# A change to a kernel

A Trainium2 kernel in raw Bass. Each change is traced through the code before it is run; then its result is given, and at the end why.

## The inputs

From the reference program:

~~~python
kernel_name = 'mk_gnn_resnorm_d1_gnn_r8_fce729'
_drawn_inputs = setup_inputs
def setup_inputs(seed: int=0):
    np.random.seed(seed)
    _w = jnp.asarray
    def _rec_inputs():
        import jax
        import jax.numpy as jnp
        _gk = jax.random.key(seed)
        x = -8.776e-05 + 1 * jax.random.normal(jax.random.fold_in(_gk, 1), (6250, 512), jnp.float32)
        _s = jax.random.randint(jax.random.fold_in(_gk, 2), (50000,), 0, 6250, jnp.int32)
        _d = jax.random.randint(jax.random.fold_in(_gk, 3), (50000,), 0, 6250, jnp.int32)
        _loop = jnp.arange(6250, dtype=jnp.int32)
        src = jnp.concatenate([_s, _d, _loop])
        dst = jnp.concatenate([_d, _s, _loop])
        _o = jnp.argsort(dst, stable=True)
        src = src[_o]
        dst = dst[_o]
        return (x, src, dst)
    x, src, dst = _rec_inputs()
    def _L0_gnn_setup():
        import jax, jax.numpy as jnp
        import numpy as np
        N_NODES = 1250
        N_EDGES = 20000
        D_IN = 512
        D_HID = 512
        D_OUT = 512
        def _gcn_norm(edge_index, n_nodes):
            loop = jnp.arange(n_nodes, dtype=edge_index.dtype)
            src = jnp.concatenate([edge_index[0], loop])
            dst = jnp.concatenate([edge_index[1], loop])
            deg = jax.ops.segment_sum(jnp.ones_like(dst, dtype=jnp.float32), dst, num_segments=n_nodes)
            dinv = jnp.where(deg > 0, jax.lax.rsqrt(jnp.maximum(deg, 1.0)), 0.0)
            norm = dinv[src] * dinv[dst]
            return (src, dst, norm)
        def _gcn_conv(x, W, b, src, dst, norm, n_nodes):
            xw = x @ W
            msg = xw[src] * norm[:, None]
            out = jax.ops.segment_sum(msg, dst, num_segments=n_nodes)
            return out + b
        key = jax.random.key(seed)
        ks = jax.random.split(key, 8)
        x = jax.random.normal(ks[0], (N_NODES, D_IN), dtype=jnp.float32)
        edge_index = jax.random.randint(ks[1], (2, N_EDGES), 0, N_NODES, dtype=jnp.int64)
        def glorot(k, fan_in, fan_out):
            s = jnp.sqrt(6.0 / (fan_in + fan_out))
            return jax.random.uniform(k, (fan_in, fan_out), dtype=jnp.float32, minval=-s, maxval=s)
        W1 = glorot(ks[2], D_IN, D_HID)
        W2 = glorot(ks[3], D_HID, D_OUT)
        W3 = glorot(ks[4], D_OUT, D_OUT)
        b1 = jnp.zeros((D_HID,), jnp.float32)
        b2 = jnp.zeros((D_OUT,), jnp.float32)
        b3 = jnp.zeros((D_OUT,), jnp.float32)
        return {'x': x, 'edge_index': edge_index, 'W1': W1, 'b1': b1, 'W2': W2, 'b2': b2, 'W3': W3, 'b3': b3}
    _L0_gnn_all = _L0_gnn_setup()
    _L0_gnn_in = {k: v for k, v in _L0_gnn_all.items() if k in ('W1', 'b1', 'W2', 'b2', 'W3', 'b3')}
    del _L0_gnn_all
    return {'x': x, 'src': src, 'dst': dst, 'L0_gnn_W1': _L0_gnn_in['W1'], 'L0_gnn_b1': _L0_gnn_in['b1'], 'L0_gnn_W2': _L0_gnn_in['W2'], 'L0_gnn_b2': _L0_gnn_in['b2'], 'L0_gnn_W3': _L0_gnn_in['W3'], 'L0_gnn_b3': _L0_gnn_in['b3']}
def setup_inputs(seed=0):
    import zlib
    import numpy as np
    out = dict(_drawn_inputs(seed))
    spreads = {'L0_gnn_b1': (0.0, 0.1), 'L0_gnn_b2': (0.0, 0.1), 'L0_gnn_b3': (0.0, 0.1)}
    factors = {}
    for name, (base, spread) in spreads.items():
        noise = np.random.default_rng([zlib.crc32(name.encode()), seed]).standard_normal(out[name].shape)
        drawn = base * np.exp(spread * noise) if base else spread * noise
        out[name] = jnp.asarray(drawn.astype(out[name].dtype))
    for name, factor in factors.items():
        out[name] = (out[name] * factor).astype(out[name].dtype)
    return out
~~~

## The kernel

This version passes the check below. Parts that the changes do not touch are left out, as marked.

~~~python
from contextlib import ExitStack
import concourse.bass as bass
from concourse import mybir
F32 = mybir.dt.float32
I32 = mybir.dt.int32
F32R = mybir.dt.float32r
BF16 = mybir.dt.bfloat16
U8 = mybir.dt.uint8
ALU = mybir.AluOpType
ACT = mybir.ActivationFunctionType
AX = mybir.AxisListType
P = 128
EPS = 1e-5
LAYERS = 3
# ... lines 15 to 19 left out
CPG = CPW * CPQ
RING_QUADS = 5
STORE_QUADS = 7
DENSE = 17
# ... lines 24 to 31 left out
BLOCK = 4
# ... lines 33 to 45 left out
def gcn_three_layers_resnorm(nc, x, src, dst, W1, b1, W2, b2, W3, b3, out):
    N, D = x.shape
# ... lines 48 to 50 left out
    LAST = N - (TILES - 1) * P
    LIST_STEPS = -(-E // (P * CPS))
# ... lines 53 to 58 left out
    TAIL_ROWS = FULL_ROWS - FULL_BLOCKS * P
    TAIL_EDGES = E - FULL_ROWS * P
    X_BATCH = 4
    LAST_WHOLE = LAST - LAST % 16
    LAST_PARTS = [(0, LAST_WHOLE), (LAST_WHOLE, LAST - LAST_WHOLE)]
# ... lines 64 to 69 stand in the diff
    CPB = GPB * LPG
    MIDS = 2 * P // LOW
    EDGES = E - N
    USED = -(-EDGES // P)
    GROUPS = -(-USED // CPG)
# ... lines 75 to 77 left out
    DENSE_GROUPS, EARLY_GROUPS = dense_groups(DENSE), dense_groups(EARLY_DENSE)
# ... lines 79 to 84 left out
    GROUP = [(layer, own) for layer in range(LAYERS) for own in range(FIRST[layer], GROUPS)]
# ... lines 86 to 88 left out
    GROUP_AT = [sum(layer < l for layer, own in GROUP) for l in range(LAYERS + 1)]
    QUAD_AT = [sum(GROUP[g][0] < l for g, a in QUAD) for l in range(LAYERS + 1)]
    QUADS_TO = [sum(h <= g for h, a in QUAD) for g in range(ALL_GROUPS)]
    LAYER_QUADS = [QUAD_AT[l + 1] - QUAD_AT[l] for l in range(LAYERS)]
    DENSE_QUADS = LAYER_QUADS[1]
    BLOCKS = (TILES - 1) // BLOCK + 1
    UNITS = BLOCKS * DENSE
    WINDOWS = DENSE * P // WINDOW
# ... lines 97 to 111 left out
    UNITS_TO = [0, DENSE_QUADS - 6, DENSE_QUADS - 24]
    LAST_TO = DENSE_QUADS - 3
    RING = STORE_QUADS * CPQ
    LOOP_TILES = TILES - 2
# ... lines 116 to 121 left out
    def unit_quads(layer):
        last = DENSE if layer == LAYERS - 1 else 0
        inner = UNITS - DENSE - last
        return ([-1] * DENSE + [UNITS_FROM + (UNITS_TO[layer] - UNITS_FROM) * k // inner for k in range(inner)]
                + [UNITS_TO[layer] + (LAST_TO - UNITS_TO[layer]) * k // DENSE for k in range(last)])
    UNIT_QUAD = [unit_quads(layer) for layer in range(LAYERS)]
    def load_quads(quads):
        at = [-1] * (BLOCK + 1)
        for b in range(2, BLOCKS):
            free = max(0, quads[(b - 1) * DENSE - 1] + 1)
            at += [free + (quads[b * DENSE] - 3 - free) * k // BLOCK for k in range(BLOCK)]
        return at
# ... lines 134 to 152 left out
    def finish_quads(layer):
        if layer > 0:
            sparse = [(first_quad(layer, LAST_GROUP[t] + 1), 0, t) for t in range(DENSE, LOOP_TILES)]
            return sorted(sparse + [(UNIT_QUAD[layer][UNITS - DENSE + t] + 1, 1, t) for t in range(DENSE)])
        ready = sorted([(first_quad(0, LAST_GROUP[t] + 1) + 2, 0, t) for t in range(EARLY_DENSE, LOOP_TILES)]
                       + [(UNIT0_QUAD[UNITS0 - EARLY_DENSE + t] + 3, 1, t) for t in range(EARLY_DENSE)])
        found, at = [], -2
        for q, late, t in ready:
            at = max(q, at + 2)
            found.append((at, late, t))
        return sorted(found)
    FINISH = [finish_quads(layer) for layer in range(LAYERS)]
    TURN_OF = [{t: k for k, (q, late, t) in enumerate(finish)} for finish in FINISH]
    def finished_at(layer, q):
        return [t for at, late, t in FINISH[layer] if at == q]
# ... lines 168 to 196 left out
    assert all(sorted(t for q, late, t in finish) == list(range(LOOP_TILES)) for finish in FINISH)
    assert all(LAST_GROUP[t] + 1 < GROUPS for t in range(LOOP_TILES)) and window_quad(WINDOWS - 1) < LAYER_QUADS[0] - 1
    assert all(q < LAYER_QUADS[layer] for layer in range(LAYERS) for q, late, t in FINISH[layer]) and EARLY[0] >= DENSE
    assert all(abs(a[0] - b[0]) > 1 for a, b in zip(FINISH[0], FINISH[0][1:])) and len(pair_of(0)) == PAIR and Y0_SLOTS == 2 * PAIR
# ... lines 201 to 205 left out
    y_dram = [nc.dram_tensor(f"y{l}_dram", [TILES * P, D], F32, kind="Internal").ap() for l in range(LAYERS)]
    with ExitStack() as ctx:
        def sb(name, shape, dt):
            return ctx.enter_context(nc.sbuf_tensor(name, shape, dt))
        def sem(name):
            return ctx.enter_context(nc.semaphore(name))
        acc = sb("acc", [P, (TILES + 1) * D], F32)
        kept = sb("kept", [P, 2, COLS], I32)
        src_idx = kept[:, 0, :]
        lo_f = kept[:, 1, :].bitcast(F32)
        idx_stage = sb("idx_stage", [P, CPS], I32)
        mask = sb("mask", [P, 2, GROUPS], F32)
        own_slot = sb("own_slot", [P, 1], F32)
        group_tile = sb("group_tile", [1, GROUPS], I32)
        mask0 = sb("mask0", [P, 2, BOUNDARY], F32)
        first_tiles = sb("first_tiles", [1, BOUNDARY], F32)
        h_sb = sb("h_sb", [P, D], F32)
        ident = sb("ident", [P, P], F32)
        ones = sb("ones", [P, P], F32)
        place_iota = sb("place_iota", [P, P], F32)
        tile_iota = sb("tile_iota", [P, TILES], F32)
        own_place = sb("own_place", [P, 1], F32)
        own_share = sb("own_share", [P, 1], F32)
        own_next = sb("own_next", [P, 1], F32)
        own_room = sb("own_room", [P, 1], F32)
        line_at = sb("line_at", [P, LINE_BLOCKS, PAIRS], F32)
        near_at = sb("near_at", [P, SHARE // NEAR], F32)
        share = sb("share", [P, 4], F32)
        line_idx = sb("line_idx", [P, LINE_BLOCKS, PAIRS], I32)
        tile_first = sb("tile_first", [P, TILES], F32)
        broken = sb("broken", [P, 13], F32)
        unordered = sb("unordered", [1, 1], I32)
# ... lines 238 to 244 stand in the diff
            row_sb = first("row_sb", [P, D], F32)
            y0_words = first("y0_words", [P, 4, D], F32)
            onehot = first("onehot", [P, STORE_QUADS, CPQ, P], F32)
            ring = first("ring", [P, RING, D], F32)
            w2_sb = first("w2_sb", [P, FB, D], F32)
            w123 = first("w123", [P, FB, D], F32)
            bias = first("bias", [P, LAYERS, D], F32)
        y_words = 2 * D
        wide0 = sb("wide0", [P, WIDE0_SLOTS, PAIR * P], F32R)
        y0_rows = sb("y0_rows", [P, 4, D], F32R)
        sb("below_dense", [P, STORE_QUADS * CPQ * P - y_words], F32)
        dense_last = sb("dense_last", [P, y_words], F32R)
        sb("ring_rows", [P, RING_QUADS * CPQ, D], F32)
        dense_first = sb("dense_first", [P, (RING - RING_QUADS * CPQ) * D], F32R)
        x_rows = sb("x_rows", [P, D], F32R)
        wide_a = sb("wide_a", [P, WIDE_SLOTS, D], F32R)
        dense_next = sb("dense_next", [P, 3 * y_words], F32R)
        above_dense = sb("above_dense", [P, D], F32R)
        assert RING - RING_QUADS * CPQ == 2 * (YSLOTS - 4) and WIDE_SLOTS == FB - 1
# ... lines 264 to 269 stand in the diff
        any_onehot = onehot[:, 0:QUADS, :, :].rearrange("p q c n -> p (q c) n")
        tmp = ring[:, 0:CPS, :].rearrange("p c d -> p (c d)")
        cut = [0]
        def carve(words):
# ... lines 274 to 296 left out
        counts_turned = h_sb[0:LIST_GROUPS, 0:2 * P]
        tile_hot = h_sb[0:LIST_GROUPS, 2 * P:2 * P + 2 * TILES].rearrange("g (k t) -> g k t", k=2)
        tile_col = h_sb[0:LIST_GROUPS, 2 * P + 2 * TILES:2 * P + 2 * TILES + 3]
# ... lines 300 to 355 left out
        y0_raw = [y0_words[:, 1, :], y0_words[:, 3, :], w2_sb[:, 2, :], w2_sb[:, 3, :]]
        a0_slots = [src_idx[:, CHUNKS:CHUNKS + PAIR * P // 4].bitcast(U8)]
        assert CHUNKS + PAIR * P // 4 <= COLS
        free_rows = y_rows[(TILES * (LAYERS - 1) - 1 - BLOCK) % YSLOTS]
        last_x = [free_rows[:, 0, :], bias[:, 2, :]]
        last_row = [row_sb, free_rows[:, 1, :]]
# ... lines 362 to 376 left out
        count_iota = row_sb[:, 0:WIDTH]
# ... lines 378 to 393 left out
        ps = ctx.enter_context(nc.psum_tensor("ps", [P, 8, 512], F32))
        ORDER_BANK, TURN_BANK, PRODUCT_BANK, DEG_BANK = 4, 4, 5, 7
        LAST_TURN_BANKS, LAST_PRODUCT_BANK = (4, 6), 2
        LIST_BANK, OWNER_BANK, HIGH_BANK = 2, 7, 0
        X_BANK, BIAS_BANK, IOTA_BANK = 4, 5, 7
# ... lines 399 to 407 left out
        x_spread = sem("x_spread")
# ... lines 409 to 466 left out
        y_ready = sem("y_ready")
        y_stored = sem("y_stored")
        y_early = sem("y_early")
        x_loaded = sem("x_loaded")
# ... lines 471 to 476 stand in the diff
        win_masks = sem("win_masks")
        win_summed = sem("win_summed")
        win_found = sem("win_found")
        win_loaded = sem("win_loaded")
# ... lines 481 to 543 left out
        def is_static(v, value):
            return isinstance(v, int) and v == value
        def node_rows(dram, t, a, rows):
            return dram[bass.ds(P * t + a, rows), :]
        def parts_of(t):
            return LAST_PARTS if is_static(t, TILES - 1) else [(0, P)]
        def parts_done(tiles):
            return 16 * (tiles + (len(LAST_PARTS) - 1 if tiles == TILES else 0))
        def tile_of(t):
            return acc[:, bass.ds(D * t, D)]
        @block.sync
        def _(sp):
# ... lines 556 to 587 left out
            for a, rows in LAST_PARTS:
# ... lines 589 to 594 left out
            def store_last_y0():
                sp.wait_ge(y0_scaled, TILES)
                sp.dma_start(node_rows(y_dram[0], TILES - 1, 0, P), acc[:, (TILES - 1) * D:TILES * D]).then_inc(y0_stored, 16)
            def store(layer, t):
                sp.wait_ge(y_ready, layer * TILES + t + 1)
                sp.dma_start(node_rows(y_dram[layer + 1], t, 0, P), acc[:, bass.ds(D * t, D)]).then_inc(y_stored, 16)
            def load_and_finish(t):
                if not is_static(t, 0):
                    sp.wait_ge(x_spread, t)
                for a, rows in parts_of(t):
                    sp.dma_start(x_sb[a:a + rows, :], node_rows(x, t, a, rows)).then_inc(x_loaded, 16)
                sp.wait_ge(o_ready, t + 1)
                for a, rows in parts_of(t):
                    sp.dma_start(node_rows(out, t, a, rows), row_sb[a:a + rows, :]).then_inc(o_stored, 16)
            def tile_work(layer, t):
                if layer < LAYERS - 1:
# ... lines 611 to 615 left out
            def load_y0(k):
# ... lines 617 to 621 left out
                sp.dma_start(y0_raw[k % Y0_SLOTS], node_rows(y_dram[0], k, 0, P)).then_inc(y0_loaded[k % Y0_SLOTS], 16)
# ... lines 623 to 656 left out
            def load_y(layer, tile):
# ... lines 658 to 660 left out
                sp.dma_start(y_rows[n % YSLOTS][:, 1, :], node_rows(y_dram[layer], source(tile), 0, P)).then_inc(y_loaded[n % YSLOTS], 16)
            def load_last_x():
                sp.wait_ge(dense_done, units_before(LAYERS - 1, BLOCKS - 1))
                sp.wait_ge(bias_spread, LAYERS - 1)
                for k in range(2):
                    t = LOOP_TILES + k
                    for a, rows in parts_of(t):
# ... lines 668 to 683 stand in the diff
                for q in range(LAYER_QUADS[0]):
                    store_a(q)
                    load_dense0(q)
                    for t in finished_at(0, q):
                        store_rows(0, t)
# ... lines 689 to 697 left out
                    sp.wait_ge(dense0_done, UNITS0)
                    load_b3()
                sp.wait_ge(y_early, 16 * BLOCK * layer)
                for k in range(1, BLOCK + 1):
                    load_y(layer, k)
# ... lines 703 to 708 stand in the diff
                for q in range(DENSE_QUADS):
                    for k in range(BLOCK + 1, TILES):
                        if LOAD_QUAD[layer][k] == q:
                            load_y(layer, k)
                    for u in range(DENSE + ASLOTS, UNITS):
                        if UNIT_QUAD[layer][u - ASLOTS] == q:
# ... lines 715 to 721 stand in the diff
                    t = LOOP_TILES + k
                    if layer < LAYERS - 1:
                        store(layer, t)
                    else:
                        sp.wait_ge(o_ready, t + 1)
                        for a, rows in parts_of(t):
                            sp.dma_start(node_rows(out, t, a, rows), last_row[k][a:a + rows, :]).then_inc(o_stored, 16)
            with order_holds(sp):
# ... lines 730 to 736 left out
                for layer in range(LAYERS):
# ... lines 738 to 746 left out
            with sp.Else():
# ... lines 748 to 754 left out
                for layer in range(LAYERS):
                    run_tiles(sp, lambda t: tile_work(layer, t))
            sp.wait_ge(o_stored, parts_done(TILES))
        @block.gpsimd
        def _(pool):
# ... lines 760 to 771 left out
            for row, by, width, base, down in rows:
                pool.iota(row, [[by, width]], base=base, channel_multiplier=down,
# ... lines 774 to 776 left out
            for row, by, width, base, down in rows:
                pool.iota(row, [[by, width]], base=base, channel_multiplier=down,
# ... lines 779 to 789 left out
            def gather(layer, s, rows, done):
                pool.indirect_dma_start(ring[:, s, :], None, y_dram[layer],
                                        bass.IndirectOffsetOnAxis(ap=rows, axis=0)).then_inc(done, 16)
# ... lines 793 to 824 left out
            def gather_any(layer, i):
                turn = pool.to_reg(layer * LIST_STEPS + 1 + i)
                rows_stored(layer)
                pool.wait_ge(any_staged, turn)
# ... lines 829 to 851 left out
        def _(pe):
# ... lines 853 to 895 left out
            at = [0]
# ... lines 897 to 987 left out
            def turn_done_tile(t):
                turn = TURN_OF[0][t]
# ... lines 990 to 994 left out
                if turn > 0:
                    pe.wait_ge(turn_copied, turn)
                    pe.wait_ge(h_ready, turn)
# ... lines 998 to 1086 left out
            def first_layer():
                for q in range(LAYER_QUADS[0]):
# ... lines 1089 to 1097 left out
                    for t in finished_at(0, q + 1):
                        turn_done_tile(t)
                    for t in finished_at(0, q):
                        multiply_tile(TURN_OF[0][t], TURN_BANK)
# ... lines 1102 to 1106 left out
            def last_tiles(layer):
# ... lines 1108 to 1112 left out
                pe.wait_ge(h_ready, LOOP_TILES)
                for j in range(2):
                    rows = tile_of(LOOP_TILES + j)
# ... lines 1116 to 1118 left out
                for j in range(2):
                    pe.wait_ge(turn_copied, LOOP_TILES + j + 1)
# ... lines 1121 to 1134 left out
            with order_holds(pe):
# ... lines 1136 to 1140 left out
                for layer in range(LAYERS):
# ... lines 1142 to 1146 left out
            with pe.Else():
                at[0] = FB
# ... lines 1149 to 1159 left out
                for layer in range(LAYERS):
# ... lines 1161 to 1166 left out
        def _(act):
            act.wait_ge(consts_ready, CONSTS)
            act.copy(iota_ps, place_iota[:, :]).then_inc(iota_spread, 1)
            act.wait_ge(edges_turned, 1)
            act.copy(dst_f, turned[:, 0:COLS]).then_inc(dst_ready, 1)
# ... lines 1172 to 1174 left out
            def copy_weights(a, b):
                for k in range(a, b):
                    act.wait_ge(w_step, k + 1)
                    act.copy(dests[k], ps[:, 5 + k % 2, :]).then_inc(w_copied, 1)
            copy_weights(0, FB)
            act.wait_ge(deg_counted, COUNTS)
            act.copy(counts.rearrange("p (b n) -> p b n", b=COUNTS),
# ... lines 1182 to 1184 left out
            act.copy(counts_turned, ps[0:LIST_GROUPS, GROUP_BANK, 256:512]).then_inc(counts_ready, 1)
            def root():
                act.wait_ge(deg_ready, 1)
                act.activation(deg[:, 1, :], deg[:, 0, :], ACT.Sqrt).then_inc(sqrt_done, 1)
            def scale_x(t):
                act.activation(tile_of(t), tile_of(t), ACT.Copy, scale=dinv[:, t:t + 1]).then_inc(y0_scaled, 1)
            def stage_rows(t):
                if not is_static(t, 0):
                    act.wait_ge(tile_turned, t)
                act.activation(row_sb[:, :], tile_of(t), ACT.Copy).then_inc(tile_staged, 1)
            def keep_turned(t):
                act.wait_ge(tile_turned, t + 1)
                if not is_static(t, 0):
                    act.wait_ge(tile_multiplied, t)
                act.activation(turned_sb, ps[:, TURN_BANK, :], ACT.Copy).then_inc(turn_copied, 1)
            def scale_rows(layer, t, h=h_sb, turn=None):
                act.wait_ge(h_ready, (layer * TILES + 1) + (t if turn is None else turn))
                act.activation(tile_of(t), h[:, :], ACT.Copy, scale=dinv[:, bass.ds(t, 1)]).then_inc(y_ready, 1)
            def spread_bias(layer):
                if layer > 0:
                    if layer == LAYERS - 1:
                        act.wait_ge(b3_loaded, 16)
                    act.copy(ps[:, BIAS_BANK, :], bias[:, layer, :]).then_inc(bias_spread, 1)
            def spread_x(t):
                act.wait_ge(x_loaded, parts_done(TILES) if is_static(t, TILES - 1) else 16 * t + 16)
                if not is_static(t, 0):
                    act.wait_ge(ln_step, LN_STEPS * t + (2 - LN_STEPS))
                act.copy(ps[:, X_BANK, :], x_sb).then_inc(x_spread, 1)
# ... lines 1213 to 1218 stand in the diff
                    stage_rows(t)
                    keep_turned(t)
                if layer < LAYERS - 1:
                    scale_rows(layer, t)
                else:
                    spread_x(t)
                    std(t)
            def copy_slots(g):
# ... lines 1227 to 1230 left out
                act.copy(slots[0:rows, g % 2, :], ps[0:rows, g % BANKS, :]).then_inc(slots_copied, 1)
            def keep_windows(windows):
                for w in windows:
# ... lines 1234 to 1237 left out
                    act.copy(a_tiles[t % 2].rearrange("p (s n) -> p s n", n=P)[:, :, WINDOW * k:WINDOW * (k + 1)],
                             ps[:, BUILD_BANK, 0:WIDTH].rearrange("p (s n) -> p s n", n=WINDOW)).then_inc(win_kept, 1)
            def high_part(layer, tile):
# ... lines 1241 to 1245 left out
                act.copy(y_parts[n % YSLOTS][:, 0, :],
                         y_rows[n % YSLOTS][:, 1, :] if tile > 0 else tile_of(source(0))).then_inc(high_ready, 1)
            def high0(k):
# ... lines 1249 to 1251 left out
                act.copy(y0_high[k % Y0_SLOTS], y0_raw[k % Y0_SLOTS]).then_inc(high0_ready, 1)
            def widen_a0(u):
# ... lines 1254 to 1257 left out
                act.copy(wide0[:, u % WIDE0_SLOTS, 0:width], a0_slots[u % A0_SLOTS][:, 0:width]).then_inc(a0_ready, 1)
            def widen_a(layer, u):
# ... lines 1260 to 1264 left out
                act.copy(wide_a[:, n % WIDE_SLOTS, 0:width], a_slots[n % ASLOTS][:, 0:width]).then_inc(a_ready, 1)
            def dense_layer(layer):
                if layer == 1:
                    for k in range(2):
                        act.wait_ge(a_stored[k], 16 * ((DENSE + 1 - k) // 2))
                    act.wait_ge(tile_multiplied, TILES)
                high_part(layer, 0)
                for u in units_at(layer, -1):
# ... lines 1273 to 1292 stand in the diff
                    windows = windows_at(q)
                    for k in splits0_at(q):
                        high0(k)
                    keep_windows(windows[:1])
                    if q + 1 == QUADS_TO[g]:
                        copy_slots(g)
                    for t in finished_at(0, q + 1):
                        keep_turned(TURN_OF[0][t])
# ... lines 1301 to 1303 left out
                    for t in finished_at(0, q):
                        scale_rows(0, t, h_sb, TURN_OF[0][t])
            def last_tiles(layer):
                if layer == 0:
                    act.wait_ge(dense0_done, UNITS0)
                    for k in range(2):
                        act.wait_ge(tile_turned, LOOP_TILES + k + 1)
                        act.activation(last_turned[k], ps[:, LAST_TURN_BANKS[k], :], ACT.Copy).then_inc(turn_copied, 1)
                for k in range(2):
# ... lines 1313 to 1319 stand in the diff
                act.wait_ge(x_all_loaded, 16 * (1 + len(LAST_PARTS)))
                for k in range(X_BATCHES):
                    for r in range(X_BATCH):
                        scale_x(X_BATCH * k + r)
# ... lines 1324 to 1326 left out
                for layer in range(LAYERS):
# ... lines 1328 to 1333 left out
            with act.Else():
# ... lines 1335 to 1337 left out
                act.wait_ge(x_all_loaded, 16 * (1 + len(LAST_PARTS)))
                for t in range(TILES):
                    scale_x(t)
                for layer in range(LAYERS):
# ... lines 1342 to 1344 left out
        def _(dve):
# ... lines 1346 to 1360 left out
            mark(dve.tensor_tensor(share[:, 1:2], own_share[:, :], near_dst[:, 0:1], ALU.subtract))
            mark(dve.tensor_tensor(share[:, 2:3], own_next[:, :], near_dst[:, SHARE:SHARE + 1], ALU.subtract))
            link(dve.tensor_tensor(share[:, 3:4], own_room[:, :], near_dst[:, 0:1], ALU.add))
            link(dve.tensor_scalar(owner, line_from, share[:, 1:2], None, ALU.is_ge))
            dve.scalar_tensor_tensor(out=owner, in0=line_from, scalar=share[:, 2:3], in1=owner,
                                     op0=ALU.is_lt, op1=ALU.mult).then_inc(owner_ready, 1)
# ... lines 1367 to 1379 left out
            link(dve.tensor_scalar(group_first, group_place.bitcast(I32), float(P), None, ALU.mult))
            link(dve.tensor_tensor(rel.rearrange("p (g c) -> p g c", c=LPG), used.rearrange("p (g c) -> p g c", c=LPG),
                                   group_first.unsqueeze(2).broadcast_to([P, LIST_GROUPS, LPG]), ALU.subtract))
# ... lines 1383 to 1394 left out
            def pack_ids():
                dve.wait_ge(line_found, 1)
                mark(dve.tensor_tensor(line_idx[:, :, :].rearrange("p b h -> p (b h)"),
                                       ps[:, OWNER_BANK, P // 2:P // 2 + LINE_BLOCKS * PAIRS],
                                       line_at[:, :, :].rearrange("p b h -> p (b h)"), ALU.add))
                mark(dve.scalar_tensor_tensor(out=packed, in0=here, scalar=SRC_BITS, in1=near_src,
                                              op0=ALU.logical_shift_left, op1=ALU.bitwise_or))
                mark(dve.tensor_scalar(sign, here, share[:, 0:1], None, ALU.subtract))
            def pack_moves():
# ... lines 1404 to 1406 left out
                mark(dve.tensor_tensor(ends, after, here, ALU.subtract))
            def drop_ends():
                caught_up()
                link(dve.tensor_scalar(moving, ends, -1.0, None, ALU.add))
                mark(dve.tensor_tensor(packed, packed, moving, ALU.bitwise_and))
            def check_loops():
                mark(dve.tensor_tensor(near_src, near_src, here, ALU.not_equal))
                caught_up()
                link(dve.scalar_tensor_tensor(out=near_src, in0=near_src, scalar=-1.0, in1=ends, op0=ALU.add, op1=ALU.add))
            def check_ends():
                link(dve.tensor_tensor(near_src, near_src, ends, ALU.mult))
                mark(dve.tensor_reduce(broken[:, 0:1], near_src, AX.X, ALU.max))
            def check_spread():
                spread = lists[:, 0:LIST_CHUNKS - SPAN]
                link(dve.tensor_tensor(spread, used[:, SPAN:LIST_CHUNKS], used[:, 0:LIST_CHUNKS - SPAN], ALU.subtract))
# ... lines 1422 to 1424 left out
                mark(dve.tensor_tensor(narrow[:, 0:at_line], near_dst[:, PAIR_REACH:LINE], near_dst[:, 0:at_line], ALU.subtract))
                link(dve.tensor_tensor(narrow[:, at_line:SHARE], far_dst, near_dst[:, at_line:SHARE], ALU.subtract))
                link(dve.tensor_reduce(broken[:, 10:11], narrow, AX.X, ALU.max))
                far = lists[:, 0:DENSE_CHUNKS + 2 * CPS]
                link(dve.tensor_tensor(far, used[:, 2:DENSE_CHUNKS + 2 * CPS + 2], used[:, 0:DENSE_CHUNKS + 2 * CPS], ALU.subtract))
# ... lines 1430 to 1478 left out
            link(dve.tensor_scalar(tile_col[:, 2:3], tile_col[:, 1:2], 1.0, None, ALU.add))
# ... lines 1480 to 1492 left out
            def keep_lines():
# ... lines 1494 to 1505 left out
                at = HIGH_BANK * 512 + EARLY_GROUPS * CPG
                dve.tensor_copy(first_tiles[:, :], turned[0:1, at:at + (BOUNDARY - 1) * CPG + 1:CPG]).then_inc(first_ready, 1)
                link(dve.tensor_copy(group_tile[:, :], turned[0:1, HIGH_BANK * 512:HIGH_BANK * 512 + CHUNKS:CPG]))
            def keep_groups():
# ... lines 1510 to 1512 left out
                mark(dve.tensor_tensor(line_vals.rearrange("p (w c) -> p w c", c=CPW), lo_f[:, 0:CHUNKS].rearrange("p (w c) -> p w c", c=CPW),
                                       firsts.unsqueeze(2).broadcast_to([P, CHUNKS // CPW, CPW]), ALU.subtract))
                dve.wait_ge(slots_ready, 1)
                mark(dve.tensor_scalar(slot_i, ps[:, IOTA_BANK, SLOT_AT:SLOT_AT + GROUPS], own_slot[:, 0:1], None, ALU.add))
                mark(dve.tensor_scalar(mask[:, 0, :], lows, own_place[:, 0:1], 0.5, ALU.is_le, ALU.mult))
# ... lines 1518 to 1523 left out
                dve.tensor_scalar(mask[:, 1, :], lows, own_place[:, 0:1], 0.5, ALU.is_gt, ALU.mult).then_inc(groups_ready, 1)
# ... lines 1525 to 1527 left out
                for part in range(2):
                    dve.scalar_tensor_tensor(out=mask0[:, part, :], in0=ps[:, GROUP_BANK, FIRST_AT:FIRST_AT + BOUNDARY],
                                             scalar=float(EARLY_DENSE - part), in1=mask[:, part, EARLY_GROUPS:EARLY_GROUPS + BOUNDARY],
                                             op0=ALU.is_ge, op1=ALU.mult).then_inc(mask0_ready, 1)
                dve.wait_ge(mask0_ready, 2)
            def invert_degrees(twice):
                d, root, t1 = deg[:, 0, :], deg[:, 1, :], deg[:, 2, :]
                dve.tensor_scalar(d, ps[:, DEG_BANK, 0:TILES], 1.0, None, ALU.add).then_inc(deg_ready, 1)
                dve.wait_ge(sqrt_done, 1)
                link(dve.reciprocal(root, root))
                link(dve.tensor_tensor(t1, root, root, ALU.mult))
                link(dve.tensor_tensor(t1, t1, d, ALU.mult))
                link(dve.tensor_scalar(t1, t1, -0.5, 1.5, ALU.mult, ALU.add))
                link(dve.tensor_tensor(dinv[:, :], root, t1, ALU.mult))
                dve.tensor_scalar(dinv_sum[:, :], dinv[:, :], twice, None, ALU.mult).then_inc(dinv_ready, 1)
# ... lines 1543 to 1564 left out
            def add_group(g, units=0):
# ... lines 1566 to 1574 left out
                for part in range(2):
                    rows = tile_of(t + part)
                    near = mask0[:, part, g:g + 1] if g < BOUNDARY else mask[:, part, own:own + 1]
                    dve.scalar_tensor_tensor(out=rows, in0=ps[:, PLACE_BANK, :], scalar=near,
                                             in1=rows, op0=ALU.mult, op1=ALU.add).then_inc(added, 1)
            def bias_rows(layer, t, h=h_sb, bank=PRODUCT_BANK, turn=None):
                k = t if turn is None else turn
                if layer == 0:
                    dve.wait_ge(tile_multiplied, k + 1)
                if h is h_sb and not (layer == 0 and is_static(k, 0)):
                    dve.wait_ge(y_ready, layer * TILES + k)
# ... lines 1586 to 1605 stand in the diff
                dve.wait_ge(w_loaded, 16 * 4)
                dve.wait_ge(ln_step, stats_done)
# ... lines 1608 to 1619 stand in the diff
                else:
                    norm_rows(t)
            def tiles_ready(layer):
                if layer == 0:
                    dve.wait_ge(y0_scaled, TILES)
# ... lines 1625 to 1627 left out
            def window_masks():
# ... lines 1629 to 1634 left out
                for b in range(WIN_BLOCKS):
                    if b > 0:
                        mark(dve.tensor_scalar(own_tile[:, b:b + 1], own_tile[:, 0:1], float(P // WPT * b), None, ALU.add))
                    mark(dve.tensor_scalar(own_node[:, b:b + 1], own_place[:, :], float(WINDOW), float(WINDOW * P * b), ALU.mult, ALU.add))
                dve.tensor_scalar(before_win, before_win, own_place[:, 0:1], None, ALU.is_gt).then_inc(win_masks, 1)
                caught_up()
            def find_windows():
                dve.wait_ge(win_summed, 1)
                for b in range(WIN_BLOCKS):
                    mark(dve.scalar_tensor_tensor(out=win_sums[:, 0:DENSE], in0=tile_iota[:, 0:DENSE], scalar=own_tile[:, b:b + 1],
                                                  in1=ps[:, BUILD_BANK, 0:DENSE], op0=ALU.is_equal, op1=ALU.mult))
                    mark(dve.scalar_tensor_tensor(out=win_sums[:, DENSE:2 * DENSE], in0=tile_iota[:, 0:DENSE], scalar=own_tile[:, b:b + 1],
                                                  in1=ps[:, BUILD_BANK, P:P + DENSE], op0=ALU.is_lt, op1=ALU.mult))
                    caught_up()
                    link(dve.tensor_reduce(win_first[:, b:b + 1], win_sums, AX.X, ALU.add))
                link(dve.tensor_tensor(win_first, win_first, own_node, ALU.subtract))
                mark(dve.tensor_scalar(win_limit, win_first, -1.0, float(DENSE_EDGES - HALF), ALU.mult, ALU.add))
                dve.tensor_copy(win_idx, win_first).then_inc(win_found, 1)
                caught_up()
            def value_windows():
# ... lines 1655 to 1663 left out
                link(dve.tensor_tensor(held, count_iota[:, 0:WIN_EDGES].unsqueeze(1).broadcast_to(wide), dst_win[:, :, 0:WIN_EDGES], ALU.subtract))
                for b in range(WIN_BLOCKS):
                    mark(dve.scalar_tensor_tensor(out=keep_win[:, b, :], in0=held[:, b, :], scalar=win_limit[:, b:b + 1],
                                                  in1=keep_win[:, b, :], op0=ALU.is_lt, op1=ALU.mult))
                caught_up()
                for b in range(WIN_BLOCKS):
                    mark(dve.tensor_scalar(held[:, b, :], dst_win[:, b, 0:WIN_EDGES], own_node[:, b:b + 1], None, ALU.subtract))
                caught_up()
                mark(dve.scalar_tensor_tensor(out=keep_win, in0=held, scalar=float(WINDOW), in1=keep_win, op0=ALU.is_lt, op1=ALU.mult))
                link(dve.scalar_tensor_tensor(out=v_win, in0=v_win, scalar=1.0, in1=held, op0=ALU.add, op1=ALU.add))
                caught_up()
                dve.tensor_tensor(v_win, v_win, keep_win, ALU.mult).then_inc(win_values, 1)
            def keep_columns(k):
                dve.wait_ge(win_turned, k + 1)
                columns = (v_cols, lo_cols)[k]
                for h in range(2):
                    dve.tensor_scalar(columns[:, h * WINDOWS:(h + 1) * WINDOWS], ps[:, TURN_BANKS[h], 0:WINDOWS],
                                      (-float(HALF + 1), 0.0)[k], None, ALU.add).then_inc(win_columns, 1)
                dve.wait_ge(win_columns, 2 * (k + 1))
            def stage_window(w):
                if w >= 2:
                    dve.wait_ge(win_built, w - 1)
                for h in range(2):
                    at = h * WINDOWS + w
                    dve.tensor_scalar(lo_hot[:, w % 2, h, :], v_iota[:, HALF:HALF + P], lo_cols[:, at:at + 1], None, ALU.is_equal)
                    one = dve.tensor_scalar(v_hot[:, w % 2, h, :], v_iota, v_cols[:, at:at + 1], None, ALU.is_equal)
# ... lines 1690 to 1701 left out
            def low_part(layer, tile):
                n = TILES * (layer - 1) + tile
                dve.wait_ge(high_ready, n + 1)
                dve.tensor_tensor(y_parts[n % YSLOTS][:, 1, :], y_rows[n % YSLOTS][:, 1, :] if tile > 0 else tile_of(source(0)),
                                  y_parts[n % YSLOTS][:, 0, :].bitcast(F32), ALU.subtract).then_inc(split_ready, 1)
            def low0(k):
                dve.wait_ge(high0_ready, k + 1)
                dve.tensor_tensor(y0_low[k % Y0_SLOTS], y0_raw[k % Y0_SLOTS], y0_high[k % Y0_SLOTS].bitcast(F32),
                                  ALU.subtract).then_inc(split0_ready, 1)
            def add0_unit(u, groups):
# ... lines 1712 to 1716 left out
                rows = tile_of(u % EARLY_DENSE)
                dve.scalar_tensor_tensor(out=rows, in0=ps[:, DENSE_BANKS[u % 2], :], scalar=0.5, in1=rows,
                                         op0=ALU.mult, op1=ALU.add).then_inc(dense0_added, 1)
            def add_unit(layer, u, groups):
# ... lines 1721 to 1725 left out
                rows = tile_of(u % DENSE)
                dve.scalar_tensor_tensor(out=rows, in0=ps[:, DENSE_BANKS[n % 2], :], scalar=0.5, in1=rows,
                                         op0=ALU.mult, op1=ALU.add).then_inc(dense_added, 1)
            def dense_layer(layer):
# ... lines 1730 to 1734 left out
                for q in range(DENSE_QUADS):
                    n = QUAD_AT[layer] + q
                    g, a = QUAD[n]
                    if q > 0:
                        for u in units_at(layer, q - 1):
                            add_unit(layer, u, max(GROUP_AT[layer], g - (1 if a == 0 else 0)))
                            units += 1
# ... lines 1742 to 1748 stand in the diff
                            dve.wait_ge(added, 2 * g)
# ... lines 1750 to 1758 stand in the diff
                    for u in units0_at(q - 1):
                        add0_unit(u, g - (1 if a == 0 else 0))
                    finish_quad(q)
                    if a == 0 and q > 0:
                        add_group(g - 1)
                    build(q)
                    for t in finished_at(0, q):
                        bias_rows(0, t, h_sb, TURN_BANK, TURN_OF[0][t])
                    for k in splits0_at(q):
                        low0(k)
            def last_tiles(layer):
                add_group(GROUP_AT[layer + 1] - 1, units_before(layer, BLOCKS) if layer > 0 else 0)
                dve.wait_ge(added, 2 * GROUP_AT[layer + 1])
                for k in range(2):
                    t = LOOP_TILES + k
# ... lines 1774 to 1780 stand in the diff
                n = TILES * i + t
                before = layer * LIST_STEPS * TILES
                dve.tensor_scalar(dst_off, dst_keep[:, bass.ds(CPS * i, CPS)], tile_first[:, bass.ds(t, 1)], None,
                                  ALU.subtract).then_inc(any_off, 1)
# ... lines 1785 to 1790 left out
                dve.tensor_tensor(tile_of(t), tile_of(t), ps[:, 0, :], ALU.add).then_inc(any_added, 1)
            linked = count[0]
            with order_holds(dve):
# ... lines 1794 to 1807 left out
                for layer in range(LAYERS):
# ... lines 1809 to 1814 left out
            with dve.Else():
# ... lines 1816 to 1833 left out
                for layer in range(LAYERS):
# ... lines 1835 to 1856 left out
~~~

## The check

Each version is built for the chip and then run in the instruction-level simulator with its race detector on. The run must end, and the outputs must be finite and agree with the reference within bounds. A version can fail by a data race, a semaphore race, a deadlock, NaN or inf, wrong values, a read of memory that it has not written, or a refusal by the build. The simulator fills memory that was never written with NaN and refuses most reads of bytes that still belong to an earlier tile. The race detector takes semaphore waits and drains, with what follows from them, as order. Queue order serves between TensorE's matmuls and transposes, except in the row-tile case below; on another engine it does not order a compute instruction's write after an earlier compute instruction's read, whatever the distance. It also counts as data races, when nothing orders them, two engines on one PSUM bank and 32-partition quadrant, reads included; two matmuls from different row tiles of one tiling mode into one bank and quadrant; and two Pool instructions in which different Q7 cores both read or both write the same 16 partitions, the cores being counted from each operand's start partition. A wait on an engine's compute instruction covers its earlier compute instructions. Most reads of SBUF or PSUM bytes last written under another tensor's name are refused, padding included.

## Change 1, to the kernel above

~~~diff
--- before.py
+++ after.py
@@ -64,6 +64,7 @@
     NEAR_PARTS = [(0, P - 16), (P - 16, 15)]
     X_BATCHES = (TILES - 1) // X_BATCH
     LN_STEPS = 6
+    NORM_STEPS = 5
     W_STEPS = 4 * FB + 4
     W_EARLY = 3 * FB + 2
     GPB = LIST_GROUPS // COUNTS
@@ -238,7 +239,7 @@
         dinv = sb("dinv", [P, TILES], F32)
         dinv_sum = sb("dinv_sum", [P, TILES], F32)
         deg = sb("deg", [P, 3, TILES], F32)
-        ln = sb("ln", [P, 12], F32)
+        ln = sb("ln", [P, 24], F32)
         with ExitStack() as shared:
             def first(name, shape, dt):
                 return shared.enter_context(nc.sbuf_tensor(name, shape, dt))
@@ -264,6 +265,7 @@
         wT, w23, w1_sb = (ring[:, CPS + k * FB:CPS + (k + 1) * FB, :] for k in range(3))
         w3_sb = w123
         x_sb = w2_sb[:, 0, :]
+        x_bufs = [x_sb, y0_words[:, 2, :]]
         turned_sb = w2_sb[:, 1, :]
         last_turned = [w2_sb[:, 2 + k, :] for k in range(2)]
         last_h = [h_sb, row_sb]
@@ -471,6 +473,10 @@
         last_x_loaded = sem("last_x_loaded")
         ln_step = sem("ln_step")
         std_ready = sem("std_ready")
+        x_turn_loaded = [sem(f"x_turn_loaded{k}") for k in range(2)]
+        norm_step = sem("norm_step")
+        root_ready = sem("root_ready")
+        scale_step = sem("scale_step")
         o_ready = sem("o_ready")
         o_stored = sem("o_stored")
         win_consts = sem("win_consts")
@@ -668,16 +674,16 @@
                         sp.dma_start(last_x[k][a:a + rows, :], node_rows(x, t, a, rows)).then_inc(last_x_loaded, 16)
             def load_x(k):
                 if k < LOOP_TILES:
-                    if k > 0:
-                        sp.wait_ge(x_spread, k)
-                    sp.dma_start(x_sb[:, :], node_rows(x, FINISH[LAYERS - 1][k][2], 0, P)).then_inc(x_loaded, 16)
+                    if k > 1:
+                        sp.wait_ge(x_spread, k - 1)
+                    sp.dma_start(x_bufs[k % 2], node_rows(x, FINISH[LAYERS - 1][k][2], 0, P)).then_inc(x_turn_loaded[k % 2], 16)
             def store_rows(layer, t):
                 k = TURN_OF[layer][t]
                 if layer < LAYERS - 1:
                     sp.wait_ge(y_ready, layer * TILES + k + 1)
                     sp.dma_start(node_rows(y_dram[layer + 1], t, 0, P), tile_of(t)).then_inc(y_early if t in EARLY else y_stored, 16)
                 else:
-                    load_x(k + 1)
+                    load_x(k + 2)
                     sp.wait_ge(o_ready, k + 1)
                     sp.dma_start(node_rows(out, t, 0, P), row_sb[:, :]).then_inc(o_stored, 16)
             def first_layer():
@@ -703,6 +709,7 @@
             def dense_layer(layer):
                 if layer == LAYERS - 1:
                     load_x(0)
+                    load_x(1)
                 for u in range(ASLOTS, DENSE + ASLOTS):
                     load_a(layer, u)
                 sp.wait_ge(y_stored, 16 * (TILES - BLOCK) * layer)
@@ -715,7 +722,10 @@
                             load_a(layer, u)
                     if layer == LAYERS - 1 and UNIT_QUAD[layer][UNITS - DENSE] + 1 == q:
                         load_last_x()
-                    for t in finished_at(layer, q):
+                    for t in finished_at(layer, q - (1 if layer == LAYERS - 1 else 0)):
+                        store_rows(layer, t)
+                if layer == LAYERS - 1:
+                    for t in finished_at(layer, DENSE_QUADS - 1):
                         store_rows(layer, t)
             def last_tiles(layer):
                 for k in range(2):
@@ -1213,6 +1223,15 @@
             def std(t):
                 act.wait_ge(ln_step, LN_STEPS * t + 5)
                 act.activation(ln[:, 9:10], ln[:, 8:9], ACT.Sqrt).then_inc(std_ready, 1)
+            def spread_turn(k):
+                act.wait_ge(x_turn_loaded[k % 2], 16 * (k // 2 + 1))
+                if k > 0:
+                    act.wait_ge(norm_step, NORM_STEPS * (k - 1) + 2)
+                act.copy(ps[:, X_BANK, :], x_bufs[k % 2]).then_inc(x_spread, 1)
+            def root_turn(k):
+                at = 12 * (k % 2)
+                act.wait_ge(norm_step, NORM_STEPS * (k + 1))
+                act.activation(ln[:, at + 9:at + 10], ln[:, at + 8:at + 9], ACT.Sqrt).then_inc(root_ready, 1)
             def any_work(layer, t):
                 if layer == 0:
                     act.wait_ge(any_added, any_done(0))
@@ -1273,20 +1292,27 @@
                     widen_a(layer, u)
                 for q in range(DENSE_QUADS):
                     g = QUAD[QUAD_AT[layer] + q][0]
+                    if layer == LAYERS - 1:
+                        for t in finished_at(layer, q - 1)[-1:]:
+                            root_turn(TURN_OF[layer][t])
                     for tile in splits_at(layer, q):
                         high_part(layer, tile)
                     if QUAD_AT[layer] + q + 1 == QUADS_TO[g]:
                         copy_slots(g)
                     if layer == LAYERS - 1:
-                        for t in finished_at(layer, q):
-                            spread_x(TURN_OF[layer][t])
+                        done = finished_at(layer, q)
+                        for t in done:
+                            spread_turn(TURN_OF[layer][t])
+                            if t != done[-1]:
+                                root_turn(TURN_OF[layer][t])
                     for u in units_at(layer, q + 1):
                         widen_a(layer, u)
-                    for t in finished_at(layer, q):
-                        if layer == LAYERS - 1:
-                            std(TURN_OF[layer][t])
-                        else:
+                    if layer < LAYERS - 1:
+                        for t in finished_at(layer, q):
                             scale_rows(layer, t, h_sb, TURN_OF[layer][t])
+                if layer == LAYERS - 1:
+                    for t in finished_at(layer, DENSE_QUADS - 1)[-1:]:
+                        root_turn(TURN_OF[layer][t])
             def first_layer():
                 for q in range(LAYER_QUADS[0]):
                     g = QUAD[q][0]
@@ -1313,7 +1339,7 @@
                     if layer < LAYERS - 1:
                         scale_rows(layer, LOOP_TILES + k, last_h[k])
                     else:
-                        std(LOOP_TILES + k)
+                        root_turn(LOOP_TILES + k)
             with order_holds(act):
                 root()
                 act.wait_ge(dinv_ready, 1)
@@ -1586,20 +1612,16 @@
                 dve.scalar_tensor_tensor(out=h[:, :], in0=ps[:, bank, :] if layer == 0 else tile_of(t),
                                          scalar=dinv_sum[:, bass.ds(t, 1)], in1=bias[:, 0, :] if layer == 0 else ps[:, BIAS_BANK, :],
                                          op0=ALU.mult, op1=ALU.add).then_inc(h_ready, 1)
-            def norm_rows(t, last=None, turn=None):
+            def norm_rows(t):
                 row = h_sb[:, :]
-                k = t if turn is None else turn
-                done = LN_STEPS * k
-                if not is_static(k, 0):
-                    dve.wait_ge(o_ready, k)
+                done = LN_STEPS * t
+                if not is_static(t, 0):
+                    dve.wait_ge(o_ready, t)
                 dve.scalar_tensor_tensor(out=row, in0=tile_of(t), scalar=dinv_sum[:, bass.ds(t, 1)], in1=ps[:, BIAS_BANK, :],
                                          op0=ALU.mult, op1=ALU.add).then_inc(ln_step, 1)
-                if last is None:
-                    dve.wait_ge(x_spread, k + 1)
-                elif last == 0:
-                    dve.wait_ge(last_x_loaded, 16 * (1 + len(LAST_PARTS)))
+                dve.wait_ge(x_spread, t + 1)
                 dve.wait_ge(ln_step, done + 1)
-                dve.tensor_tensor(row, row, ps[:, X_BANK, :] if last is None else last_x[last], ALU.add).then_inc(ln_step, 1)
+                dve.tensor_tensor(row, row, ps[:, X_BANK, :], ALU.add).then_inc(ln_step, 1)
                 dve.wait_ge(ln_step, done + 2)
                 dve.bn_stats(ln[:, 0:6], row).then_inc(ln_step, 1)
                 stats_done = dve.to_reg(done + 3)
@@ -1608,12 +1630,40 @@
                 dve.bn_aggr(ln[:, 6:8], ln[:, 0:6]).then_inc(ln_step, 1)
                 dve.wait_ge(ln_step, done + 4)
                 dve.tensor_scalar(ln[:, 8:9], ln[:, 7:8], EPS, None, ALU.add).then_inc(ln_step, 1)
-                dve.wait_ge(std_ready, k + 1)
+                dve.wait_ge(std_ready, t + 1)
                 dve.reciprocal(ln[:, 10:11], ln[:, 9:10]).then_inc(ln_step, 1)
                 dve.wait_ge(ln_step, done + 6)
-                if last != 1 and not is_static(k, 0):
+                if not is_static(t, 0):
+                    dve.wait_ge(o_stored, 16 * t)
+                dve.tensor_scalar(row_sb[:, :], row, ln[:, 6:7], ln[:, 10:11], ALU.subtract, ALU.mult).then_inc(o_ready, 1)
+            norm_h = [h_sb[:, :], y0_words[:, 0, :]]
+            def begin_norm(k, t, last=None):
+                h, at, done = norm_h[k % 2], 12 * (k % 2), NORM_STEPS * k
+                if k > 1:
+                    dve.wait_ge(o_ready, k - 1)
+                dve.scalar_tensor_tensor(out=h, in0=tile_of(t), scalar=dinv_sum[:, t:t + 1], in1=ps[:, BIAS_BANK, :],
+                                         op0=ALU.mult, op1=ALU.add).then_inc(norm_step, 1)
+                if last is None:
+                    dve.wait_ge(x_spread, k + 1)
+                elif last == 0:
+                    dve.wait_ge(last_x_loaded, 16 * (1 + len(LAST_PARTS)))
+                dve.wait_ge(norm_step, done + 1)
+                dve.tensor_tensor(h, h, ps[:, X_BANK, :] if last is None else last_x[last], ALU.add).then_inc(norm_step, 1)
+                dve.wait_ge(norm_step, done + 2)
+                dve.bn_stats(ln[:, at:at + 6], h).then_inc(norm_step, 1)
+                dve.wait_ge(norm_step, done + 3)
+                dve.bn_aggr(ln[:, at + 6:at + 8], ln[:, at:at + 6]).then_inc(norm_step, 1)
+                dve.wait_ge(norm_step, done + 4)
+                dve.tensor_scalar(ln[:, at + 8:at + 9], ln[:, at + 7:at + 8], EPS, None, ALU.add).then_inc(norm_step, 1)
+            def finish_norm(k, last=None):
+                h, at = norm_h[k % 2], 12 * (k % 2)
+                dve.wait_ge(root_ready, k + 1)
+                dve.reciprocal(ln[:, at + 10:at + 11], ln[:, at + 9:at + 10]).then_inc(scale_step, 1)
+                dve.wait_ge(scale_step, k + 1)
+                if last != 1 and k > 0:
                     dve.wait_ge(o_stored, 16 * k)
-                dve.tensor_scalar(row_sb[:, :] if last is None else last_row[last][:, :], row, ln[:, 6:7], ln[:, 10:11], ALU.subtract, ALU.mult).then_inc(o_ready, 1)
+                dve.tensor_scalar(row_sb[:, :] if last is None else last_row[last][:, :], h, ln[:, at + 6:at + 7], ln[:, at + 10:at + 11],
+                                  ALU.subtract, ALU.mult).then_inc(o_ready, 1)
             def rows(layer, t):
                 if layer < LAYERS - 1:
                     bias_rows(layer, t)
@@ -1742,7 +1792,11 @@
                     finish_quad(n)
                     if a == 0 and q > 0:
                         add_group(g - 1, units_before(layer, 0) + units)
-                    for t in finished_at(layer, q):
+                    if layer == LAYERS - 1:
+                        for t in finished_at(layer, q - 1)[-1:]:
+                            finish_norm(TURN_OF[layer][t])
+                    done = finished_at(layer, q)
+                    for t in done:
                         if t < DENSE:
                             dve.wait_ge(dense_added, units_before(layer, 0) + units)
                         else:
@@ -1750,9 +1804,14 @@
                         if layer < LAYERS - 1:
                             bias_rows(layer, t, turn=TURN_OF[layer][t])
                         else:
-                            norm_rows(t, turn=TURN_OF[layer][t])
+                            begin_norm(TURN_OF[layer][t], t)
+                            if t != done[-1]:
+                                finish_norm(TURN_OF[layer][t])
                     for tile in splits_at(layer, q):
                         low_part(layer, tile)
+                if layer == LAYERS - 1:
+                    for t in finished_at(layer, DENSE_QUADS - 1)[-1:]:
+                        finish_norm(TURN_OF[layer][t])
             def first_layer():
                 for q in range(LAYER_QUADS[0]):
                     g, a = QUAD[q]
@@ -1774,7 +1833,10 @@
                     if layer < LAYERS - 1:
                         bias_rows(layer, t, last_h[k], LAST_PRODUCT_BANK + k)
                     else:
-                        norm_rows(t, k)
+                        begin_norm(t, t, k)
+                if layer == LAYERS - 1:
+                    for k in range(2):
+                        finish_norm(LOOP_TILES + k, k)
             def stage_any(i):
                 dve.tensor_copy(idx_stage[:, :], src_idx[:, bass.ds(CPS * i, CPS)]).then_inc(any_staged, 1)
             def add_any(layer, i, t):
~~~

### Trace

1. The diff in order.
 - `NORM_STEPS = 5`. `ln` grows from 12 to 24 columns.
 - `x_bufs` adds `y0_words[:, 2, :]` beside `x_sb`.
 - Five new semaphores: two `x_turn_loaded`, `norm_step`, `root_ready`, `scale_step`.
 - SP: `load_x` alternates buffers and runs two turns ahead. Layer 2 stores move one quad later.
 - ACT: `spread_turn` and `root_turn` replace `spread_x` and `std` in the ordered branch. The last root of a quad moves into the next quad.
 - DVE: `norm_rows` keeps only the generic form. `begin_norm` and `finish_norm` use `norm_h = [h_sb, y0_words[:, 0, :]]` and a half of `ln` each. `last_tiles` begins both tiles, then finishes both.

2. Sizes. N = 6250 gives TILES = 49, LOOP_TILES = 47, LAST = 106. Turns are 0..46, then 47 and 48. `ln` costs 48 bytes more per partition, and its highest column is 12+10 = 22 of 24. The space total rests on omitted sizes, and the growth is small.

3. Names over the `y0_words` bytes. The assert `Y0_SLOTS == 2 * PAIR` with four `y0_raw` entries gives PAIR = 2. `y0_rows` is declared in the same stacked region as `y0_words`. Would layer 2 read bytes last written as `y0_rows`? Buffer 2 is filled by `sp.dma_start(x_bufs[k % 2], ...)` before ACT copies it, under the name `y0_words`. Row 0 is wholly written by the first operation of `begin_norm(1)` before any read. The dense slots are accounted for by `dense_last`, `dense_first` and `dense_next`: 1 + (YSLOTS-4) + 3 slots, none in `y0_rows`. The places of `a_slots` and the other carved views are left out; no printed line puts a layer 2 user there.

4. Is the first overwrite of those rows ordered after layer 0? The y0 users end with the dense0 units. DVE's `add0_unit` consumes their results, and later layers go through `y_ready` and stores that SP waits for before the layer 2 loads. SP's earlier waits thus carry that chain before `load_x(1)`, and DVE itself is far past it. Ordered.

5. X buffers by hand. `load_x(0)` and `load_x(1)` wait for nothing in buffers 0 and 1. `load_x(2)` waits `x_spread >= 1`, so spread 0 has read buffer 0. `load_x(3)` waits 2, and `load_x(46)` waits 45, which is spread 44. `load_x(47)` is skipped. Turn 5 waits `x_turn_loaded[1] >= 48`: loads 1, 3, 5. Load 5 issues only after spread 3, which waited for 32, so two loads never share a semaphore in flight. This meets the Trainium skill's warning in "DMA: Bandwidth & Descriptors" about shared DMA semaphores.

6. X_BANK. `spread_turn(k)` waits `norm_step >= 5(k-1)+2`, which is the add of turn k-1 that read the bank. DVE waits `x_spread >= k+1` before its own add. For turn 1 the value is 2, and for turn 46 it is 227. There is one writer and one reader with no overlap. BIAS_BANK is only read.

7. The h rows and `ln` halves. Begin k waits `o_ready >= k-1` for k > 1, so finish k-2 has completed its read of the same h and of `ln[at+6]` and `ln[at+10]`. Finish k-2 had also waited for `root_ready >= k-1`, so ACT's read and write are over. Inside begin, each dependent step has a wait: 5k+1, +2, +3, +4. ACT's root waits 5(k+1), all five. The reciprocal is followed by a wait on `scale_step >= k+1`. The Trainium skill's VectorE page says that DRAIN does not make same-engine reads safe; these waits do. Begin 0 has no explicit h_sb wait, but SP's and DVE's layer start follows the `y_ready` chain that ends ACT's h_sb reads.

8. Output row. `finish_norm(k)` waits `o_stored >= 16k`, so the store of k-1 has landed before row_sb is rewritten. Turn 47 waits 752 and uses row_sb. Turn 48 uses `free_rows[:, 1, :]`, a separate row with no wait needed.

9. Deadlock question: three finishes in one quad q would make `spread_turn(k)` need `load_x(k)` from `store_rows(k-2)` in SP quad q+1, after `load_a` that may need ACT's later `widen_a`. Can three occur? Dense finishes follow `(LAST_TO - UNITS_TO) * k // DENSE` = 21k//17, distinct quads. Sparse finishes follow distinct `LAST_GROUP` values if a tile spans more than one group; that list is omitted. The earlier code had `spread_x` for all tiles before `std` for any, with `load_x(k+1)` inside the store of k after store k-1 waited for `o_ready`. Three in a quad would have blocked it by that cycle, and it ran. So at most two occur.

10. Two in quad q, turns k-1 and k, with k-2 at q-1. ACT quad q: root k-2, spread k-1, root k-1, spread k. DVE quad q: finish k-2, begin k-1, finish k-1, begin k. SP quad q: loads of q, then store k-2, whose first act is `load_x(k)`, waiting `x_spread >= k-1`, met in ACT quad q-1. Finish k-1 needs the store of k-2, also in SP quad q. Nothing goes round.

11. Do the loads placed before the delayed stores close a cycle? `load_a` in SP quad q follows units of quad q, widened in ACT quad q-1. In the final stretch units come at most one a quad, and WIDE_SLOTS = FB-1 leaves slack; there stores are dense. Before it, sparse finishes lie apart and the stores they need are old. DVE adds units before `finish_norm`, so PE's dense banks are released first. `load_last_x` asks for units before the last block, which finish by DVE quad U. The waits of `load_a` and `load_y` are omitted; the printed schedule shows no loop.

12. Tail. The loop ends with root, finish and store for quad DENSE_QUADS-1, at its last member on ACT and DVE, and all members on SP. Then begin 47 waits `o_ready >= 46`, begin 48 waits 47, finish 47 needs root_ready 48, and finish 48 needs 49. ACT gives roots at norm_step 240 and 245, both already issued by DVE before the finishes. Last x loads are awaited in begin 47 for both tiles: 16·3 = 48.

13. Generic branch: `norm_rows(t)` still pairs `x_spread`, six `ln_step` and `std_ready` with `spread_x` and `std`. The added semaphores are not needed there. Values are the same formula in both branches, and operands are legal: one PSUM tensor input at most per DVE operation.

14. Forecast: no fault follows from the printed lines. The riskiest new access is the DMA and DVE reuse of `y0_words` rows 2 and 0. It is closed within layer 2 by `sp.wait_ge(x_spread, k - 1)` and `dve.wait_ge(o_ready, k - 1)`, and before it by the layer 0 dense chain. What remains is an omitted view in those rows or an omitted wait in the loads.

Verdict before the run: it passes the check (chance of passing: 84 in 100).

### Result

The version passed the check. It also gave the right result on a Trainium2 chip.

## Why change 1 passed

A near version failed with a semaphore race:

~~~text
SemaphoreRace: Activation (I-22917) waits for semaphore $172 x_loaded >= 432, which can be met by SP (I-1889) (incremented it to 432) and also by SP (I-1893) (incremented it to 448): on hardware the wait may pass after either.
~~~

From that version to this one:

~~~diff
--- before.py
+++ after.py
@@ -474,4 +474,5 @@
         ln_step = sem("ln_step")
         std_ready = sem("std_ready")
+        x_turn_loaded = [sem(f"x_turn_loaded{k}") for k in range(2)]
         norm_step = sem("norm_step")
         root_ready = sem("root_ready")
@@ -676,5 +677,5 @@
                     if k > 1:
                         sp.wait_ge(x_spread, k - 1)
-                    sp.dma_start(x_bufs[k % 2], node_rows(x, FINISH[LAYERS - 1][k][2], 0, P)).then_inc(x_loaded, 16)
+                    sp.dma_start(x_bufs[k % 2], node_rows(x, FINISH[LAYERS - 1][k][2], 0, P)).then_inc(x_turn_loaded[k % 2], 16)
             def store_rows(layer, t):
                 k = TURN_OF[layer][t]
@@ -1224,5 +1225,5 @@
                 act.activation(ln[:, 9:10], ln[:, 8:9], ACT.Sqrt).then_inc(std_ready, 1)
             def spread_turn(k):
-                act.wait_ge(x_loaded, 16 * k + 16)
+                act.wait_ge(x_turn_loaded[k % 2], 16 * (k // 2 + 1))
                 if k > 0:
                     act.wait_ge(norm_step, NORM_STEPS * (k - 1) + 2)
~~~

The easiest place to break is the prefetch. `load_x(k + 2)` puts two DMAs from the SP queue in flight.

In the near version both raise `x_loaded`, and turn 26 waits for 16·26 + 16 = 432. Load 27 issues once `x_spread >= 26`, which spread 25 meets, so loads 26 and 27 can overlap. The message says the wait for 432 can be met by the increment to 432 and also by the one to 448. These are likely loads 26 and 27. The DMA page of the Trainium skill gives the same rule: each of up to 16 engines adds its own 1, completion is not FIFO per issuing engine, and two DMAs in flight on one semaphore can fill each other's count. ACT could then copy an x tile that has not fully landed.

Here each parity has its own semaphore. Load 26 raises `x_turn_loaded[0]` to 16·14 = 224, the value turn 26 waits for. The next load on it, 28, first waits `x_spread >= 27`, and that increment comes from spread 26, after its own wait has passed. Load 27 counts on `x_turn_loaded[1]`. The same wait keeps load 28 from overwriting buffer 0 before spread 26 has read it.

The kernel before the change kept one load in flight: `load_x(k)` waited `x_spread >= k`, so one `x_loaded` was safe.

The trace in hindsight. Step 5 decided it. Its counts hold: turn 5 waits for 48, and load 5 issues after spread 3, which waited for 32.

Step 6 is false in "BIAS_BANK is only read": `spread_bias` writes it with `act.copy(ps[:, BIAS_BANK, :], bias[:, layer, :])`. The turn code only reads it.

Steps 2, 3, 4, 7, 9 and 11 lean on omitted lines, for sizes, carved views, layer-start waits, `LAST_GROUP` and the waits of `load_a` and `load_y`. The pass settles that this build fits and that the simulator finds no deadlock, race or foreign bytes in `y0_words`. The chip run shows the right result there.

To carry over. When a prefetch deepens from one DMA in flight to two, check for each wait on a load's semaphore that every later load on that semaphore which the wait does not count is issued only after that wait has passed, or after the increments that it counts have arrived.
